# A change to a kernel

A Trainium2 kernel in raw Bass. Each change is traced through the code before it is run; then its result is given, and at the end why.

## The inputs

From the reference program:

~~~python
kernel_name = 'mk_macaron_d1_jaxref_r8_457fb9'
_drawn_inputs = setup_inputs
def setup_inputs(seed: int=0):
    np.random.seed(seed)
    _w = jnp.asarray
    def _L0_attn_setup():
        import jax, jax.numpy as jnp
        import numpy as np
        D_MODEL = 128
        NUM_HEADS = 16
        HEAD_DIM = D_MODEL // NUM_HEADS
        LN_EPS = 1e-05
        def _layernorm(x, gamma, beta):
            mu = jnp.mean(x, axis=-1, keepdims=True)
            var = jnp.mean(jnp.square(x - mu), axis=-1, keepdims=True)
            return (x - mu) * jax.lax.rsqrt(var + LN_EPS) * gamma + beta
        key = jax.random.key(seed)
        ks = jax.random.split(key, 7)
        B, S, D = (2, 256, D_MODEL)
        x = jax.random.normal(ks[0], (B, S, D), dtype=jnp.float32)
        lim1 = 1.0 / np.sqrt(D)
        W1 = jax.random.uniform(ks[1], (D, 4 * D), minval=-lim1, maxval=lim1, dtype=jnp.float32)
        b1 = jax.random.uniform(ks[2], (4 * D,), minval=-lim1, maxval=lim1, dtype=jnp.float32)
        W2 = jax.random.uniform(ks[3], (D, D), minval=-lim1, maxval=lim1, dtype=jnp.float32)
        b2 = jax.random.uniform(ks[4], (D,), minval=-lim1, maxval=lim1, dtype=jnp.float32)
        gamma = jnp.ones((D,), dtype=jnp.float32)
        beta = jnp.zeros((D,), dtype=jnp.float32)
        return {'x': x, 'W1': W1, 'b1': b1, 'W2': W2, 'b2': b2, 'gamma': gamma, 'beta': beta}
    _L0_attn_in = _L0_attn_setup()
    def _L0_ffn_setup():
        import jax, jax.numpy as jnp
        import numpy as np
        D_MODEL = 128
        D_FF = 512
        NUM_EXPERTS = 8
        TOP_K = 2
        B, S = (4, 512)
        key = jax.random.key(seed)
        ks = jax.random.split(key, 7)
        s_dm = 1.0 / np.sqrt(D_MODEL)
        s_ff = 1.0 / np.sqrt(D_FF)
        return {'x': jax.random.normal(ks[0], (B, S, D_MODEL), jnp.float32), 'router_w': jax.random.normal(ks[1], (D_MODEL, NUM_EXPERTS), jnp.float32) * s_dm, 'router_b': jnp.zeros((NUM_EXPERTS,), jnp.float32), 'w1': jax.random.normal(ks[2], (NUM_EXPERTS, D_MODEL, D_FF), jnp.float32) * s_dm, 'b1': jnp.zeros((NUM_EXPERTS, D_FF), jnp.float32), 'w2': jax.random.normal(ks[3], (NUM_EXPERTS, D_FF, D_MODEL), jnp.float32) * s_ff, 'b2': jnp.zeros((NUM_EXPERTS, D_MODEL), jnp.float32)}
    _L0_ffn_in = _L0_ffn_setup()
    _d = {'L0_attn_x': _L0_attn_in['x'], 'L0_attn_W1': _L0_attn_in['W1'], 'L0_attn_b1': _L0_attn_in['b1'], 'L0_attn_W2': _L0_attn_in['W2'], 'L0_attn_b2': _L0_attn_in['b2'], 'L0_attn_gamma': _L0_attn_in['gamma'], 'L0_attn_beta': _L0_attn_in['beta'], 'L0_ffn_router_w': _L0_ffn_in['router_w'], 'L0_ffn_router_b': _L0_ffn_in['router_b'], 'L0_ffn_w1': _L0_ffn_in['w1'], 'L0_ffn_b1': _L0_ffn_in['b1'], 'L0_ffn_w2': _L0_ffn_in['w2'], 'L0_ffn_b2': _L0_ffn_in['b2']}
    _x0 = _d['L0_attn_x']
    _d['L0_attn_x'] = jax.random.normal(jax.random.fold_in(jax.random.key(seed), 1), (8, 256, 128), dtype=_x0.dtype)
    del _x0
    return _d
def setup_inputs(seed=0):
    import zlib
    import numpy as np
    out = dict(_drawn_inputs(seed))
    spreads = {'L0_attn_gamma': (1.0, 0.2),
     'L0_attn_beta': (0.0, 0.1),
     'L0_ffn_router_b': (0.0, 0.1),
     'L0_ffn_b1': (0.0, 0.1),
     'L0_ffn_b2': (0.0, 0.1)}
    factors = {}
    for name, (base, spread) in spreads.items():
        noise = np.random.default_rng([zlib.crc32(name.encode()), seed]).standard_normal(out[name].shape)
        drawn = base * np.exp(spread * noise) if base else spread * noise
        out[name] = jnp.asarray(drawn.astype(out[name].dtype))
    for name, factor in factors.items():
        out[name] = (out[name] * factor).astype(out[name].dtype)
    return out
~~~

## The kernel

This version passes the check below. Parts that the changes do not touch are left out, as marked.

~~~python
from contextlib import ExitStack
import numpy as np
import concourse.bass as bass
from concourse import mybir
F32 = mybir.dt.float32
F32R = mybir.dt.float32r
F16 = mybir.dt.float16
BF16 = mybir.dt.bfloat16
I32 = mybir.dt.int32
U32 = mybir.dt.uint32
ALU = mybir.AluOpType
ACT = mybir.ActivationFunctionType
AX = mybir.AxisListType
P = 128
D = 128
BATCH, SEQ = 8, 256
TOKENS = BATCH * SEQ
TILES = TOKENS // P
TPB = SEQ // P
# ... lines 20 to 23 left out
EXPERTS, FF = 8, 512
CHUNKS = FF // P
TOPK = 2
SLOT_TILES = 40
# ... lines 28 to 34 left out
class Steps:
# ... lines 36 to 40 left out
    def settle(self):
        self.engine.wait_ge(self.semaphore, self.turn + self.count)
# ... lines 43 to 50 left out
def wait(engine, semaphore, value):
    if not isinstance(value, int) or value > 0:
        engine.wait_ge(semaphore, value)
def macaron(nc, x, W1, b1, W2, b2, gamma, beta, router_w, router_b, w1, fb1, w2, fb2, out):
    ctx = ExitStack()
    with ctx:
        def sb(name, shape, dt=F32):
            return ctx.enter_context(nc.sbuf_tensor(name, shape, dt))
# ... lines 59 to 61 left out
        y_rows = nc.dram_tensor("y_rows", [TOPK * TOKENS + SLOT_TILES * P, D], F32).ap()
        ident = sb("ident", [P, P])
        ones = sb("ones", [P, P])
        ones_h = sb("ones_h", [P, P], BF16)
        before = sb("before", [P, P], BF16)
        iota = sb("iota", [P, P])
        token_id = sb("token_id", [P, TILES])
        rank_of = sb("rank_of", [P, EXPERTS])
        spare_row = sb("spare_row", [P, SLOT_TILES])
        quarter = sb("quarter", [P, HG])
        ones8 = sb("ones8", [P, EXPERTS])
        records = sb("records", [P, EXPERTS, RECORD])
# ... lines 74 to 79 stand in the diff
        w_in_lo = sb("w_in_lo", [P, 4 * D], F32R)
        w_out = sb("w_out", [P, D])
        w_out_g = sb("w_out_g", [P, D])
        cols = sb("cols", [P, 6])
        beta_all = sb("beta_all", [P, P])
        yb_all = sb("yb_all", [P, D])
        spread = sb("spread", [P, 4, GROUPS, P], F32R)
        X = sb("X", [P, TILES, D])
# ... lines 88 to 93 stand in the diff
        weighed = sb("weighed", [P, TILES, EXPERTS])
        chosen_place = sb("chosen_place", [P, TOPK, TILES, EXPERTS])
        top = sb("top", [P, TOPK, TILES])
        first = sb("first", [P, TILES])
        half_gate = sb("half_gate", [P, TOPK, TILES])
        chosen = sb("chosen", [P, TILES, EXPERTS], BF16)
        running = sb("running", [P, 1 + EXPERTS * TILES])
        place = sb("place", [P, EXPERTS, TILES])
        n_int = sb("n_int", [P, EXPERTS], I32)
        n_tiles = sb("n_tiles", [P, EXPERTS])
        n_upto = sb("n_upto", [P, EXPERTS])
        base = sb("base", [P, EXPERTS])
        te_cmp = sb("te_cmp", [1, SLOT_TILES, EXPERTS])
        te_sum = sb("te_sum", [1, SLOT_TILES])
        tile_expert = sb("tile_expert", [1, SLOT_TILES], I32)
        slot_i = sb("slot_i", [P, TOPK * TILES], I32)
        slot_f = sb("slot_f", [P, TOPK * TILES])
        slot_lo_i = sb("slot_lo_i", [P, TOPK * TILES], I32)
        slot_hi_i = sb("slot_hi_i", [P, TOPK * TILES], I32)
        region = sb("region", [P, TILES * TOPK * D])
        YL = region[:].rearrange("p (t j d) -> p t j d", j=TOPK, d=D)
        A = region[:].rearrange("p (n j q) -> p n j q", j=HG, q=SEQ)
        halves, N = region[:].bitcast(F16), TOPK * TILES
        in_tile = halves[:, 0:N * P].rearrange("p (n s) -> p n s", n=N)
        tile_hot = halves[:, N * P:N * (P + SLOT_TILES)].rearrange("p (n s) -> p n s", n=N)
        tile_load = halves[:, N * (P + SLOT_TILES):N * (P + 3 * SLOT_TILES)].rearrange(
# ... lines 120 to 128 left out
        WB = sb("WB", [P, RING, RECORD])
        HT = sb("HT", [P, 2, CHUNKS, P])
        YG = sb("YG", [P, RING, D])
        XTr = HT[:].rearrange("p a c q -> p a (c q)")
        XA = sb("XA", [P, TPB, D])
# ... lines 134 to 138 left out
        uv_pre = sb("uv_pre", [P, TPB, 2 * D])
        U = sb("U", [P, TILES, D])
        XN = U
        VP = sb("VP", [P, 2, TPB, D + 32])
        KS = sb("KS", [P, 2, GROUPS, SEQ], F32R)
        QS = sb("QS", [P, GROUPS, SEQ])
        QM = sb("QM", [P, 2, GROUPS, HG, SEQ], F32R)
        AT = sb("AT", [P, GROUPS, SEQ])
        Z = sb("Z", [P, TPB, D])
        YT = sb("YT", [P, TPB, P])
        zst = sb("zst", [P, TPB, 6])
        z_sum = sb("z_sum", [P, TPB])
        z_diff = sb("z_diff", [P, TPB])
        z_var = sb("z_var", [P, TPB])
        z_half = sb("z_half", [P, TPB])
        z_step = sb("z_step", [P, TPB])
        z_rstd = sb("z_rstd", [P, TPB])
# ... lines 156 to 164 stand in the diff
        scattered = [sem(f"scattered{k}") for k in range(RING)]
        y_back = [sem(f"y_back{k}") for k in range(4)]
        w_loads = [sem(f"w_loads{k}") for k in range(2)]
        x_in = [sem(f"x_in{k}") for k in range(4)]
        made, loaded, bias_ps, bias_out, set_up, spread_zero, router_in = (
            S[n] for n in ("made", "loaded", "bias_ps", "bias_out", "set_up", "spread_zero", "router_in"))
        LOADS = 9
        MADE = 16
        x_t = x.rearrange("(t p) d -> p t d", p=P)
        out_t = out.rearrange("(t p) d -> p t d", p=P)
        R_B2, R_RB, R_UV, R_YB = 0, EXPERTS * D, EXPERTS * D + EXPERTS, EXPERTS * D + EXPERTS + 2 * D
        OWN_PER_PAIR = 2 * 17
        QTR = TILES // 4
        block = ctx.enter_context(nc.Block())
        @block.sync
        def _(sp):
            sp.dma_start(X[:, 0:QTR, :], x_t[:, 0:QTR, :]).then_inc(x_in[0], 16)
            sp.dma_start(rw[:], router_w).then_inc(router_in, 16)
            sp.dma_start(row[:, R_RB:R_UV], router_b.rearrange("(a e) -> a e", a=1)).then_inc(router_in, 16)
            for k in range(1, 4):
                sp.dma_start(X[:, k * QTR:(k + 1) * QTR, :], x_t[:, k * QTR:(k + 1) * QTR, :]).then_inc(x_in[k], 16)
            sp.wait_ge(x_in[3], 16)
# ... lines 187 to 189 left out
            def ffn(f):
                for c in range(4):
                    sp.wait_ge(S["xn_ready"], 4 * f + c + 1)
                    sp.dma_start(xn_rows[c * QTR * P:(c + 1) * QTR * P, :].rearrange("(t p) d -> p t d", p=P),
                                 XN[:, c * QTR:(c + 1) * QTR, :]).then_inc(S["stored_xn"], 16)
                for k in range(RING):
                    sp.wait_ge(scattered[k], 16 * (f + 1) * SLOT_TILES // RING)
                for c in range(4):
                    rows = y_rows[c * QTR * P * TOPK:(c + 1) * QTR * P * TOPK, :]
                    sp.dma_start(YL[:, c * QTR:(c + 1) * QTR, :, :],
                                 rows.rearrange("(t p j) d -> p t j d", p=P, j=TOPK)).then_inc(y_back[c], 16)
            ffn(0)
            ffn(1)
            for c in range(4):
                sp.wait_ge(S["x_out"], 4 + (c + 1))
                sp.dma_start(out_t[:, c * QTR:(c + 1) * QTR, :], X[:, c * QTR:(c + 1) * QTR, :]).then_inc(S["stored"], 16)
            sp.wait_ge(S["stored"], 64)
        @block.gpsimd
        def _(pool):
# ... lines 209 to 238 left out
            pool.tensor_copy(beta_all[:], cols[:, 1:2].to_broadcast([P, P])).then_inc(set_up, 1)
            pool.tensor_scalar(w_out_g[:], w_out[:], cols[:, 0:1], 1.0, ALU.mult, ALU.mult).then_inc(set_up, 1)
            pool.tensor_copy(w_in_hi[:], w_in[:]).then_inc(set_up, 1)
            pool.wait_ge(set_up, 3)
            pool.tensor_tensor(w_in_lo[:], w_in[:], w_in_hi[:].bitcast(F32), ALU.subtract).then_inc(set_up, 1)
# ... lines 244 to 251 left out
            def ffn(f):
                n0, r0 = f * SLOT_TILES, f * (SLOT_TILES // RING)
                def gather(s, k):
                    pool.wait_ge(S["src_staged"], s + (n0 + 1))
                    pool.sem_inc(S["passed"], 1)
                    pool.indirect_dma_start(XG[:, k, :], None, xn_rows,
                                            bass.IndirectOffsetOnAxis(ap=src_s[k][:], axis=0)).then_inc(gathered[k], 16)
                def scatter(s, k):
                    pool.wait_ge(S["y_ready"], s + (n0 + 1))
                    pool.sem_inc(S["passed"], 1)
# ... lines 262 to 276 left out
            def masks(b, par):
                for r in range(2):
                    pool.wait_ge(S["rep_out"], b * 4 + (r + 1))
                    if r == 0:
                        wait(pool, S["s_ps"], (b - 1) * 8)
                    pool.sem_inc(S["passed"], 1)
# ... lines 283 to 285 left out
                    last.then_inc(S["qm_ready"], 1)
            def prepare(b):
                wait(pool, S["xt_ps"], b)
                pool.sem_inc(S["passed"], 1)
                pool.tensor_copy(XA[:], XN[:, bass.ds(b * TPB, TPB), :]).then_inc(S["xa_ready"], 1)
            ffn(0)
            pool.wait_ge(S["xn_attn"], 1)
            prepare(0)
            pool.wait_ge(S["xn_attn"], 2)
            prepare(1)
            masks(0, 0)
            pool.tensor_tensor(X[:], X[:], yb_all[:].unsqueeze(1).to_broadcast([P, TILES, D]), ALU.add
                               ).then_inc(S["x_biased"], 1)
            prepare(2)
            masks(1, 1)
            with pool.Fori(1, BATCH // 2 - 1) as i:
                prepare(i * 2 + 1)
                masks(i * 2, 0)
                prepare(i * 2 + 2)
                masks(i * 2 + 1, 1)
            prepare(BATCH - 1)
            masks(BATCH - 2, 0)
            masks(BATCH - 1, 1)
            ffn(1)
        @block.tensor
# ... lines 311 to 354 stand in the diff
                mm.then_inc(S["map_ps"], 1)
                if f == 0:
                    pe.wait_ge(bias_out, 5)
                def turn(s, k, g):
                    pe.wait_ge(gathered[k], (g + (f * SLOT_TILES // RING + 1)) * 16)
                    wait(pe, S["xt_ready"], s + (n0 - 1))
                    pe.transpose(PS[:, k % 2, 0:P], XG[:, k, :], ident[:]).then_inc(S["xg_t_ps"], 1)
                def up(s, k):
                    pe.wait_ge(S["xt_ready"], s + (n0 + 1))
                    pe.wait_ge(S["w_staged"], s + (n0 + 1))
                    wait(pe, S["gelu_out"], (s + (n0 - 1)) * CHUNKS)
                    for c in range(CHUNKS):
                        mm = pe.matmul(PS[:, 2 + k % 2, c * P:(c + 1) * P], WB[:, k, C_W1 + c:C_W1 + FF:CHUNKS],
                                       XT[:, k, :], start=True, stop=True)
                    mm.then_inc(S["up_ps"], 1)
                def down(s, k):
                    wait(pe, S["y_ready"], s + (n0 - 1))
                    for c in range(CHUNKS):
                        pe.wait_ge(S["gelu_out"], (s + n0) * CHUNKS + (c + 1))
                        mm = pe.matmul(PS[:, 4 + k % 2, 0:D], HT[:, k % 2, c, :],
                                       WB[:, k, C_W2 + c * D:C_W2 + (c + 1) * D],
                                       start=(c == 0), stop=(c == CHUNKS - 1))
                    mm.then_inc(S["down_ps"], 1)
# ... lines 378 to 391 left out
            def project(b, part):
                if part == "turn":
                    pe.wait_ge(S["xa_ready"], b + 1)
                    if isinstance(b, int) and b < 3:
                        wait(pe, S["rep_out"], 4 * (b - 1) + 3)
                    else:
                        pe.wait_ge(S["yt_out"], b - 2)
                    for t in range(TPB):
                        mm = pe.transpose(PS[:, 5, t * P:(t + 1) * P], XA[:, t, :], ident[:])
                    mm.then_inc(S["xt_ps"], 1)
                elif part == "qk":
                    pe.wait_ge(S["xt_split"], b + 1)
                    if isinstance(b, int) and b < 3:
                        wait(pe, S["rep_out"], 4 * b)
                    else:
                        pe.wait_ge(S["y_out"], b - 2)
                    for c in range(2):
                        q = slice((2 + c) * D, (3 + c) * D)
                        for n, (w, m) in enumerate(((w_in_hi, xt_hi), (w_in_hi, xt_lo), (w_in_lo, xt_hi))):
                            mm = pe.matmul(PS[:, 4, c * SEQ:(c + 1) * SEQ], w[:, q], m[:], start=(n == 0), stop=(n == 2))
                    mm.then_inc(S["qk_ps"], 1)
                else:
                    pe.wait_ge(S["rep_out"], b * 4 + 1)
                    wait(pe, S["z_gated"], b * 2 - 2)
                    for t in range(TPB):
                        q = slice(t * P, (t + 1) * P)
                        for n, (m, w) in enumerate(((xt_hi, w_in_hi), (xt_lo, w_in_hi), (xt_hi, w_in_lo))):
                            mm = pe.matmul(PS[:, 4, t * 2 * D:(t + 1) * 2 * D], m[:, q], w[:, 0:2 * D],
                                           start=(n == 0), stop=(n == 2))
                    mm.then_inc(S["uv_ps"], 1)
            def replicate(b, r):
                c, bank = r // 2, (4, 5, 5, 4)[r]
                if r == 0:
                    pe.wait_ge(S["qk_split"], b + 1)
                elif r == 1:
                    wait(pe, S["z_gated"], b * 2 - 3)
                elif r == 2:
                    pe.wait_ge(S["rep_out"], b * 4 + 2)
                else:
                    pe.wait_ge(S["uv_biased"], b + 1)
                for h in range(2):
# ... lines 433 to 435 left out
                    mm = pe.matmul(PS[:, bank, h * SEQ:(h + 1) * SEQ], spread[:, 2 * c + 1, g, :], qk_lo[:, c, :],
                                   start=False, stop=True)
                mm.then_inc(S["rep_ps"], 1)
            def scores(b, par, n):
                g, kt = n // 2, n % 2
                if n % 4 == 0:
                    pe.wait_ge(S["qm_ready"], b * 2 + (n // 4 + 1))
                    pe.wait_ge(S["rep_out"], b * 4 + (n // 4 + 3))
                wait(pe, S["s_act"], b * 8 + (n - 1))
                for h in range(2):
                    mm = pe.matmul(PS[:, 2 * (n % 2) + h, :], KS[:, par, g, kt * P:(kt + 1) * P],
                                   QM[:, par, g, 2 * h:2 * h + 2, :].rearrange("p j q -> p (j q)"),
                                   start=True, stop=True)
                mm.then_inc(S["s_ps"], 1)
            def attend(b, par, g):
                pe.wait_ge(S["uv_act"], b + 1)
                if g % 2 == 0:
                    wait(pe, S["at_out"], b * 2 + (g // 2 - 1))
                pe.wait_ge(S["s_act"], b * 8 + (2 * g + 2))
                for kt in range(TPB):
                    for j in range(HG):
                        h = (HG * g + j) * HD
                        mm = pe.matmul(PS[32 * j:32 * j + 32, 6 + g // 2, (g % 2) * SEQ:(g % 2 + 1) * SEQ],
                                       VP[:, par, kt, h:h + 32], A[:, (2 * g + kt) % 4, j, :],
                                       start=(kt == 0), stop=(kt == TPB - 1), tile_position=(0, 32 * j))
                mm.then_inc(S["av_ps"], 1)
            def back(b, t):
# ... lines 463 to 466 left out
                elif t == 0:
                    pe.wait_ge(S["xt_split"], b + 3)
                else:
                    pe.wait_ge(S["rep_out"], b * 4 + 9)
                for g in range(GROUPS):
                    mm = pe.transpose(PS[:, 5 - t, g * P:(g + 1) * P], AT[:, g, t * P:(t + 1) * P], ident[:])
                mm.then_inc(S["z_ps"], 1)
            def output(b, part):
                if part == "turn":
                    pe.wait_ge(S["z_centred"], b + 1)
                    if not isinstance(b, int) or b < BATCH - 2:
                        pe.wait_ge(S["rep_out"], b * 4 + 11)
                    for t in range(TPB):
                        mm = pe.transpose(PS[:, 5, t * P:(t + 1) * P], Z[:, t, :], ident[:])
                    mm.then_inc(S["yt_ps"], 1)
                else:
                    pe.wait_ge(S["yt_out"], b + 1)
                    if not isinstance(b, int) or b < BATCH - 2:
                        pe.wait_ge(S["rep_out"], b * 4 + 12)
                    for t in range(TPB):
                        mm = pe.matmul(PS[:, 4, t * D:(t + 1) * D], YT[:, t, :], w_out_g[:], start=True, stop=True)
                    mm.then_inc(S["y_ps"], 1)
# ... lines 489 to 524 left out
            def attention():
                pe.wait_ge(S["y_ready"], SLOT_TILES)
                pe.wait_ge(S["gelu_out"], SLOT_TILES * CHUNKS)
# ... lines 528 to 535 left out
                project(1, "turn")
                project(1, "qk")
                step(0, 0, older=False)
                step(1, 1)
                with pe.Fori(1, BATCH // 2 - 1) as i:
                    step(i * 2, 0)
                    step(i * 2 + 1, 1)
                step(BATCH - 2, 0, newer=1)
# ... lines 544 to 553 stand in the diff
        @block.scalar
        def _(act):
            act.dma_start(row[:, R_B2:R_RB], fb2.rearrange("(a e) d -> a (e d)", a=1)).then_inc(loaded, 16)
            act.dma_start(row[:, R_UV:R_YB], b1[0:2 * D].rearrange("(a e) -> a e", a=1)).then_inc(loaded, 16)
            act.dma_start(row[:, R_YB:R_YB + D], b2.rearrange("(a e) -> a e", a=1)).then_inc(loaded, 16)
            act.dma_start(cols[:, 0:1], gamma.rearrange("(p a) -> p a", a=1)).then_inc(loaded, 16)
            act.dma_start(cols[:, 1:2], beta.rearrange("(p a) -> p a", a=1)).then_inc(loaded, 16)
            for c in (2, 3):
                act.dma_start(cols[:, 2 + c:3 + c],
                              b1[c * D:(c + 1) * D].rearrange("(p a) -> p a", a=1)).then_inc(loaded, 16)
# ... lines 564 to 577 stand in the diff
                                 PS[:, h, :].rearrange("p (e d) -> p e d", d=D)).then_inc(bias_out, 1)
# ... lines 579 to 586 stand in the diff
                    for c in range(CHUNKS):
                        act.activation(HT[:, k % 2, c, :], PS[:, 2 + k % 2, c * P:(c + 1) * P], ACT.Gelu,
                                       bias=WB[:, k, C_B1 + c:C_B1 + c + 1]).then_inc(S["gelu_out"], 1)
                for k in range(RING):
                    gelu(k, k)
                with act.Fori(1, SLOT_TILES // RING) as g:
                    for k in range(RING):
                        gelu(g * RING + k, k)
            def silu_scores(b, n):
                act.wait_ge(S["s_ps"], b * 8 + (n + 1))
                if n % 2 == 0:
                    wait(act, S["av_ps"], b * 4 + (n // 2 - 1))
                act.activation(A[:, n % 4, :, :].rearrange("p j q -> p (j q)"),
                               PS[:, 2 * (n % 2):2 * (n % 2) + 2, :].rearrange("p a q -> p (a q)"),
                               ACT.Silu).then_inc(S["s_act"], 1)
            def silu_qk(b):
                act.wait_ge(S["qk_ps"], b + 1)
                wait(act, S["qk_split"], b)
                for c in range(2):
                    a = act.activation(QK[:, c, :], PS[:, 4, c * SEQ:(c + 1) * SEQ], ACT.Silu, bias=cols[:, 4 + c:5 + c])
                a.then_inc(S["qk_act"], 1)
            def silu_uv(b, par):
                act.wait_ge(S["uv_biased"], b + 1)
                wait(act, S["av_ps"], (b - 1) * 4)
                act.activation(U[:, bass.ds(b * TPB, TPB), :], uv_pre[:, :, 0:D], ACT.Silu)
                act.activation(VP[:, par, :, 0:D], uv_pre[:, :, D:2 * D], ACT.Silu).then_inc(S["uv_act"], 1)
            def copy_keys(b, par, r):
                act.wait_ge(S["rep_ps"], b * 4 + (r + 1))
                wait(act, S["s_ps"], (b - 1) * 8)
                act.copy(KS[:, par, 2 * (r - 2):2 * (r - 1), :],
                         PS[:, 7 - r, :].rearrange("p (g q) -> p g q", g=2)).then_inc(S["rep_out"], 1)
# ... lines 618 to 646 left out
        def _(dve):
            own = Steps(dve, S["dve_own"])
            link = own.done
            def ln_coefficients(st, mu, rs, w):
                dve.tensor_tensor(w[1], st[:, :, 2], st[:, :, 5], ALU.add)
                dve.tensor_tensor(mu, st[:, :, 1], st[:, :, 4], ALU.add)
                link(dve.tensor_tensor(w[0], st[:, :, 1], st[:, :, 4], ALU.subtract))
                dve.tensor_scalar(w[1], w[1], 1.0 / D, EPS, ALU.mult, ALU.add)
                dve.tensor_scalar(mu, mu, 0.5, None, ALU.mult)
                link(dve.scalar_tensor_tensor(out=w[0], in0=w[0], scalar=0.25, in1=w[0], op0=ALU.mult, op1=ALU.mult))
                link(dve.tensor_tensor(w[1], w[1], w[0], ALU.add))
                dve.tensor_scalar(w[3], w[1], -0.5, None, ALU.mult)
                link(dve.tensor_scalar(rs.bitcast(I32), w[1].bitcast(I32), -0.5, float(RSQRT_SEED), ALU.mult, ALU.add))
                for _ in range(NEWTON):
                    link(dve.tensor_tensor(w[2], rs, rs, ALU.mult))
                    link(dve.tensor_tensor(w[2], w[2], w[3], ALU.mult))
                    link(dve.scalar_tensor_tensor(out=rs, in0=w[2], scalar=1.5, in1=rs, op0=ALU.add, op1=ALU.mult))
            def tile_stats(t):
                return dve.bn_stats(stats[:, t, :], X[:, t, :])
            def coefficients():
                ln_coefficients(stats[:], mean[:], rstd[:], [w[:] for w in scr])
            def normalize_rows(first_t, end_t):
                for t in range(first_t, end_t):
                    n = dve.tensor_scalar(XN[:, t, :], X[:, t, :], mean[:, t:t + 1], rstd[:, t:t + 1],
                                          ALU.subtract, ALU.mult)
# ... lines 672 to 693 stand in the diff
                    link(dve.tensor_tensor(weighed[:], LG[:],
                                           top[:, j, :].unsqueeze(2).to_broadcast([P, TILES, EXPERTS]), ALU.is_equal))
                    link(dve.tensor_tensor(weighed[:], weighed[:], ranks, ALU.mult))
                    link(dve.tensor_reduce(first[:], weighed[:], AX.X, ALU.max))
                    link(dve.tensor_tensor(one_hot[:, j, :, :], ranks,
                                           first[:].unsqueeze(2).to_broadcast([P, TILES, EXPERTS]), ALU.is_equal))
                    if j == 0:
                        link(dve.scalar_tensor_tensor(out=LG[:], in0=one_hot[:, 0, :, :], scalar=-3.0e38, in1=LG[:],
                                                      op0=ALU.mult, op1=ALU.add))
                dve.tensor_tensor(scr[0][:], top[:, 1, :], top[:, 0, :], ALU.subtract).then_inc(S["tops_diff"], 1)
                dve.tensor_tensor(chosen[:], one_hot[:, 0, :, :], one_hot[:, 1, :, :], ALU.add).then_inc(S["chosen_made"], 1)
                dve.wait_ge(S["counts_ps"], f + 1)
                link(dve.tensor_tensor_scan(running[:, 1:], ones[:], PS[:, 7, 0:P], 0.0, ALU.mult, ALU.add))
                upto = running[:, 1:].rearrange("p (e t) -> p e t", t=TILES)
                earlier = running[:, 0:EXPERTS * TILES].rearrange("p (e t) -> p e t", t=TILES)
                ahead = PS[:, 6, 0:P].rearrange("p (e t) -> p e t", t=TILES)
                dve.tensor_tensor(place[:], earlier, ahead, ALU.add)
                link(dve.scalar_tensor_tensor(out=n_int[:], in0=upto[:, :, TILES - 1], scalar=float(P - 1),
                                              in1=earlier[:, :, 0], op0=ALU.add, op1=ALU.subtract))
                link(dve.tensor_scalar(n_int[:], n_int[:], 7, None, ALU.logical_shift_right))
                link(dve.tensor_copy(n_tiles[:], n_int[:]))
                link(dve.tensor_tensor_scan(n_upto[:], ones8[:], n_tiles[:], 0.0, ALU.mult, ALU.add))
                link(dve.tensor_tensor(base[:], n_upto[:], n_tiles[:], ALU.subtract))
                link(dve.scalar_tensor_tensor(out=base[:], in0=base[:], scalar=float(P), in1=earlier[:, :, 0],
                                              op0=ALU.mult, op1=ALU.subtract))
                link(dve.tensor_tensor(place[:], place[:], base[:].unsqueeze(2).to_broadcast([P, EXPERTS, TILES]), ALU.add))
                link(dve.tensor_tensor(chosen_place[:], one_hot[:], place[:].rearrange("p e t -> p t e").unsqueeze(1)
                                       .to_broadcast([P, TOPK, TILES, EXPERTS]), ALU.mult))
                link(dve.tensor_reduce(slot_f[:], chosen_place[:].rearrange("p j t e -> p (j t) e"), AX.X, ALU.add))
                link(dve.tensor_copy(slot_i[:], slot_f[:]))
                dve.tensor_scalar(slot_lo_i[:], slot_i[:], P - 1, None, ALU.bitwise_and)
                link(dve.tensor_scalar(slot_hi_i[:], slot_i[:], 7, None, ALU.logical_shift_right))
                N = TOPK * TILES
                link(dve.tensor_tensor(tile_hot, iota[:, 0:SLOT_TILES].unsqueeze(1).to_broadcast([P, N, SLOT_TILES]),
# ... lines 728 to 738 stand in the diff
                link(dve.tensor_scalar(half_gate[:, 0, :], scr[3][:], 0.5, None, ALU.mult))
                link(dve.tensor_tensor(half_gate[:, 1, :], half_gate[:, 0, :], scr[1][:], ALU.mult))
                link(dve.tensor_tensor(te_cmp[:], iota[0:1, 0:SLOT_TILES].unsqueeze(2).to_broadcast([1, SLOT_TILES, EXPERTS]),
                                       n_upto[0:1, :].unsqueeze(1).to_broadcast([1, SLOT_TILES, EXPERTS]), ALU.is_ge))
                link(dve.tensor_reduce(te_sum[:], te_cmp[:], AX.X, ALU.add))
                link(dve.tensor_scalar(tile_expert[:], te_sum[:], float(EXPERTS - 1), None, ALU.min))
                dve.wait_ge(S["map_ps"], f + 1)
                link(dve.tensor_copy(slot_map[:], PS[:, 5, 0:2 * SLOT_TILES].rearrange("p (a s) -> p a s", a=2)))
                link(dve.tensor_copy(src_row[:], slot_map[:, 0, :]))
                link(dve.tensor_scalar(dst_f[:], slot_map[:, 1, :], 0.0, None, ALU.is_equal))
                link(dve.tensor_tensor(dst_f[:], dst_f[:], spare_row[:], ALU.mult))
                link(dve.scalar_tensor_tensor(out=dst_f[:], in0=dst_f[:], scalar=-1.0, in1=slot_map[:, 1, :],
                                              op0=ALU.add, op1=ALU.add))
                link(dve.scalar_tensor_tensor(out=dst_row[:], in0=slot_map[:, 0, :], scalar=float(TOPK), in1=dst_f[:],
                                              op0=ALU.mult, op1=ALU.add))
                def stage_src(s, k):
                    wait(dve, S["xg_t_ps"], s + (n0 - 3))
                    dve.tensor_copy(src_s[k][:], src_row[:, bass.ds(s, 1)]).then_inc(S["src_staged"], 1)
                def stage_weights(s, k):
                    wait(dve, S["y_ready"], s + (n0 - 3))
# ... lines 759 to 761 left out
                def evacuate_x(s, k):
                    dve.wait_ge(S["xg_t_ps"], s + (n0 + 1))
                    wait(dve, S["up_ps"], s + (n0 - 3))
                    dve.tensor_copy(XT[:, k, :], PS[:, k % 2, 0:P]).then_inc(S["xt_ready"], 1)
                def evacuate_y(s, k, g):
                    wait(dve, scattered[k], (g + f * (SLOT_TILES // RING)) * 16)
                    dve.tensor_copy(dst_s[k][:], dst_row[:, bass.ds(s, 1)]).then_inc(S["dst_staged"], 1)
                    dve.wait_ge(S["down_ps"], s + (n0 + 1))
                    dve.wait_ge(S["w_staged"], s + (n0 + 1))
                    dve.tensor_tensor(YG[:, k, :], PS[:, 4 + k % 2, 0:D], WB[:, k, C_B2:RECORD], ALU.add
# ... lines 772 to 775 left out
                            stage_src(g * RING + k + AHEAD, (k + AHEAD) % RING)
                        if not (is_last and k + 2 >= RING):
                            evacuate_x(g * RING + k + 2, (k + 2) % RING)
                        evacuate_y(g * RING + k, k, g)
                        if not (is_last and k + 3 >= RING):
                            stage_weights(g * RING + k + 3, (k + 3) % RING)
                for s in range(RING):
                    stage_src(s, s)
                if f == 0:
                    for k in range(2):
                        dve.wait_ge(w_loads[k], 32 - 16 * k)
                for s in range(3):
                    stage_weights(s, s)
                for s in range(2):
                    evacuate_x(s, s)
                    if s + RING < AHEAD:
                        stage_src(s + RING, s)
                group(0)
                with dve.Fori(1, SLOT_TILES // RING - 2) as g:
                    group(g)
                group(SLOT_TILES // RING - 2, before_last=True)
                group(SLOT_TILES // RING - 1, is_last=True)
                if f == 0:
                    dve.wait_ge(loaded, 16 * LOADS)
                for c in range(4):
                    dve.wait_ge(y_back[c], (f + 1) * 16)
                    for j in range(TOPK):
                        for t in range(c * QTR, (c + 1) * QTR):
                            n = dve.scalar_tensor_tensor(out=X[:, t, :], in0=YL[:, t, j, :], scalar=half_gate[:, j, t:t + 1],
                                                         in1=X[:, t, :], op0=ALU.mult, op1=ALU.add)
                        if j == 0:
                            link(n)
                    n.then_inc(S["x_out"], 1)
                    if f == 0:
                        dve.wait_ge(S["x_out"], c + 1)
# ... lines 811 to 817 left out
            def split_x(b):
                dve.wait_ge(S["xt_ps"], b + 1)
                wait(dve, S["uv_ps"], b)
                link(dve.tensor_copy(xt_hi[:], PS[:, 5, 0:SEQ]))
                dve.tensor_tensor(xt_lo[:], PS[:, 5, 0:SEQ], xt_hi[:].bitcast(F32), ALU.subtract).then_inc(S["xt_split"], 1)
            def split_qk_high(b):
                dve.wait_ge(S["qk_act"], b + 1)
                wait(dve, S["rep_ps"], b * 4)
                own.mark(dve.tensor_copy(qk_hi[:], QK[:]))
            def split_qk_low(b):
                own.settle()
                dve.tensor_tensor(qk_lo[:], QK[:], qk_hi[:].bitcast(F32), ALU.subtract).then_inc(S["qk_split"], 1)
            def bias_uv(b):
                dve.wait_ge(S["uv_ps"], b + 1)
                wait(dve, S["uv_act"], b)
                dve.tensor_tensor(uv_pre[:], PS[:, 4, :].rearrange("p (t d) -> p t d", t=TPB),
                                  uvb_all[:].unsqueeze(1).to_broadcast([P, TPB, 2 * D]), ALU.add).then_inc(S["uv_biased"], 1)
            def copy_queries(b, r):
                dve.wait_ge(S["rep_ps"], b * 4 + (r + 1))
                wait(dve, S["qm_ready"], b * 2 + (r - 1))
                dve.tensor_copy(QS[:, 2 * r:2 * r + 2, :], PS[:, 4 + r, :].rearrange("p (g q) -> p g q", g=2)
                                ).then_inc(S["rep_out"], 1)
            def copy_heads(b, h):
                dve.wait_ge(S["av_ps"], b * 4 + (2 * h + 2))
                wait(dve, S["z_ps"], b * 2)
                dve.tensor_copy(AT[:, 2 * h:2 * h + 2, :], PS[:, 6 + h, :].rearrange("p (g q) -> p g q", g=2)
                                ).then_inc(S["at_out"], 1)
            def gate(b, t):
                dve.wait_ge(S["z_ps"], b * 2 + (t + 1))
                if t == 0:
                    wait(dve, S["yt_ps"], b)
                heads = PS[:, 5 - t, :].rearrange("p (h r) -> p h r", r=32)[:, :, 0:HD]
                u = U[:, bass.ds(b * TPB + t, 1), :].rearrange("p a (h r) -> p (a h) r", r=HD)
                dve.scalar_tensor_tensor(out=Z[:, t, :].rearrange("p (h r) -> p h r", r=HD), in0=heads,
                                         scalar=0.5 / SEQ, in1=u, op0=ALU.mult, op1=ALU.mult).then_inc(S["z_gated"], 1)
# ... lines 853 to 887 left out
            def copy_yt(b):
                dve.wait_ge(S["yt_ps"], b + 1)
                wait(dve, S["y_ps"], b)
                dve.tensor_copy(YT[:], PS[:, 5, 0:SEQ].rearrange("p (t d) -> p t d", t=TPB)).then_inc(S["yt_out"], 1)
            def copy_y(b):
                dve.wait_ge(S["y_ps"], b + 1)
                dve.tensor_copy(Y[:], PS[:, 4, 0:TPB * D].rearrange("p (t d) -> p t d", t=TPB)).then_inc(S["y_out"], 1)
            def add_y(b):
                own.settle()
                dve.wait_ge(S["y_out"], b + 1)
                dve.wait_ge(S["x_biased"], 1)
# ... lines 899 to 960 left out
            def attention():
                split_x(0)
                normalize_rows(TPB, TILES)
# ... lines 964 to 971 left out
                step(0, older=False, root=False)
                step(1, root=False)
                with dve.Fori(0, BATCH // 2 - 2) as i:
                    own.enter(i, OWN_PER_PAIR)
                    step(i * 2 + 2)
                    step(i * 2 + 3)
                own.leave(BATCH // 2 - 2)
# ... lines 979 to 984 stand in the diff
                z_stats(b)
                root()
                add_y(b - 1)
                z_sums()
                z_centre()
# ... lines 990 to 999 stand in the diff
            ffn(1)
INPUTS = ["L0_attn_x", "L0_attn_W1", "L0_attn_b1", "L0_attn_W2", "L0_attn_b2", "L0_attn_gamma", "L0_attn_beta",
          "L0_ffn_router_w", "L0_ffn_router_b", "L0_ffn_w1", "L0_ffn_b1", "L0_ffn_w2", "L0_ffn_b2"]
def kernel(**inputs):
    import concourse.bacc as bacc
    from concourse.bass_utils import run_bass_kernel_spmd
    nc = bacc.Bacc("TRN2", target_bir_lowering=False, num_devices=1)
# ... lines 1007 to 1016 left out
    return result.results[0]["out"].reshape(BATCH, SEQ, D)
~~~

## The check

Each version is built for the chip and then run in the instruction-level simulator with its race detector on. The run must end, and the outputs must be finite and agree with the reference within bounds. A version can fail by a data race, a semaphore race, a deadlock, NaN or inf, wrong values, a read of memory that it has not written, or a refusal by the build. The simulator fills memory that was never written with NaN and refuses most reads of bytes that still belong to an earlier tile.

## Change 1, to the kernel above

~~~diff
--- before.py
+++ after.py
@@ -74,6 +74,7 @@
         row = sb("row", [1, EXPERTS * D + EXPERTS + 2 * D + D])
         rw = sb("rw", [P, EXPERTS])
         rb_all = sb("rb_all", [P, EXPERTS])
+        rw_sum = sb("rw_sum", [P, EXPERTS])
         uvb_all = sb("uvb_all", [P, 2 * D])
         w_in = sb("w_in", [P, 4 * D])
         w_in_hi = sb("w_in_hi", [P, 4 * D], F32R)
@@ -88,6 +89,7 @@
         stats = sb("stats", [P, TILES, 6])
         mean = sb("mean", [P, TILES])
         rstd = sb("rstd", [P, TILES])
+        shift = sb("shift", [P, TILES])
         scr = [sb(f"scr{i}", [P, TILES]) for i in range(5)]
         LG = sb("LG", [P, TILES, EXPERTS])
         one_hot = sb("one_hot", [P, TOPK, TILES, EXPERTS])
@@ -156,9 +158,9 @@
         Y = sb("Y", [P, TPB, D])
         PS = ctx.enter_context(nc.psum_tensor("PS", [P, 8, 512], F32))
         names = """made passed loaded router_in  bias_ps bias_out set_up spread_zero dve_own
-            ln_x xn_ready xn_t_ps xn_t logits_ps tops_diff exp_top chosen_made counts_ps
+            ln_x xn_ready x_t_ps x_t_out logits_ps tops_diff exp_top chosen_made counts_ps
             load_made map_ps src_staged xg_t_ps xt_ready w_staged up_ps gelu_out down_ps y_ready y_loaded
-            dst_staged x_out xn_attn xa_ready x_biased xt_ps xt_split qk_ps qk_act uv_ps uv_biased uv_act qk_split rep_ps rep_out qm_ready
+            dst_staged x_out x_final ln_ready xn_attn xa_ready x_biased xt_ps xt_split qk_ps qk_act uv_ps uv_biased uv_act qk_split rep_ps rep_out qm_ready
             s_ps s_act av_ps at_out z_ps z_gated z_centred yt_ps yt_out y_ps y_out stored stored_xn""".split()
         S = {n: sem(n) for n in names}
         gathered = [sem(f"gathered{k}") for k in range(RING)]
@@ -311,44 +313,55 @@
         def _(pe):
             pe.wait_ge(made, MADE)
             pe.wait_ge(router_in, 32)
-            pe.matmul(PS[:, 3, 0:EXPERTS], ones[0:1, :], row[:, R_RB:R_UV], start=True, stop=True).then_inc(bias_ps, 1)
+            pe.matmul(PS[:, 2, 0:EXPERTS], ones[0:1, :], row[:, R_RB:R_UV], start=True, stop=True)
+            pe.matmul(PS[:, 2, EXPERTS:2 * EXPERTS], ones[:], rw[:], start=True, stop=True).then_inc(bias_ps, 1)
             def biases():
                 pe.wait_ge(loaded, 16 * LOADS)
-                pe.wait_ge(S["xn_t"], 4)
+                pe.wait_ge(S["x_t_out"], 4)
                 for h in range(2):
                     pe.matmul(PS[:, h, :], ones[0:1, :], row[:, 512 * h:512 * h + 512],
                               start=True, stop=True).then_inc(bias_ps, 1)
+                pe.wait_ge(bias_out, 1)
                 pe.matmul(PS[:, 2, 0:2 * D], ones[0:1, :], row[:, R_UV:R_YB], start=True, stop=True)
                 pe.wait_ge(set_up, 1)
                 pe.matmul(PS[:, 2, 2 * D:3 * D], beta_all[:], w_out[:], start=True, stop=False)
                 pe.matmul(PS[:, 2, 2 * D:3 * D], ones[0:1, :], row[:, R_YB:R_YB + D], start=False, stop=True
                           ).then_inc(bias_ps, 1)
+            def turn_rows(f, c):
+                if f == 0:
+                    pe.wait_ge(x_in[c], 16)
+                else:
+                    pe.wait_ge(S["x_final"], 1 if c < 3 else 2)
+                wait(pe, S["x_t_out"], 4 * f + c - 1)
+                for k in range(QTR):
+                    mm = pe.transpose(PS[:, c % 2, k * P:(k + 1) * P], X[:, c * QTR + k, :], ident[:])
+                mm.then_inc(S["x_t_ps"], 1)
+            def router_products(f, c):
+                pe.wait_ge(S["x_t_out"], 4 * f + c + 1)
+                for k in range(QTR):
+                    t = c * QTR + k
+                    mm = pe.matmul(PS[:, 3, t * EXPERTS:(t + 1) * EXPERTS], XTr[:, c % 2, k * P:(k + 1) * P], rw[:],
+                                   start=True, stop=True)
+                mm.then_inc(S["logits_ps"], 1)
             def ffn(f):
                 n0 = f * SLOT_TILES
-                def turn_rows(c):
-                    pe.wait_ge(S["xn_ready"], 4 * f + c + 1)
-                    wait(pe, S["xn_t"], 4 * f + c - 1)
-                    for k in range(QTR):
-                        mm = pe.transpose(PS[:, c % 2, k * P:(k + 1) * P], XN[:, c * QTR + k, :], ident[:])
-                    mm.then_inc(S["xn_t_ps"], 1)
-                turn_rows(0)
-                for c in range(4):
-                    if c < 3:
-                        turn_rows(c + 1)
-                    pe.wait_ge(S["xn_t"], 4 * f + c + 1)
-                    for k in range(QTR):
-                        t = c * QTR + k
-                        mm = pe.matmul(PS[:, 4, t * EXPERTS:(t + 1) * EXPERTS], XTr[:, c % 2, k * P:(k + 1) * P], rw[:],
-                                       start=True, stop=True)
-                    mm.then_inc(S["logits_ps"], 1)
                 if f == 0:
+                    turn_rows(0, 0)
+                    for c in range(3):
+                        turn_rows(0, c + 1)
+                        router_products(0, c)
+                    router_products(0, 3)
                     biases()
+                else:
+                    turn_rows(1, 3)
+                    router_products(1, 3)
                 pe.wait_ge(S["chosen_made"], f + 1)
                 every = chosen[:].rearrange("p t e -> p e t")
                 pe.matmul(PS[:, 6, 0:P], before[:], every, start=True, stop=True)
                 pe.matmul(PS[:, 7, 0:P], ones_h[:], every, start=True, stop=True).then_inc(S["counts_ps"], 1)
-                pe.wait_ge(S["load_made"], f + 1)
                 for n in range(TOPK * TILES):
+                    if n % TILES == 0:
+                        pe.wait_ge(S["load_made"], TOPK * f + n // TILES + 1)
                     mm = pe.matmul(PS[:, 5, 0:2 * SLOT_TILES], in_tile[:, n, :],
                                    tile_load[:, n, :, :].rearrange("p a s -> p (a s)"),
                                    start=(n == 0), stop=(n == TOPK * TILES - 1))
@@ -544,10 +557,17 @@
                 step(BATCH - 1, 1, newer=0)
                 b = BATCH - 1
                 attend(b, 1, 3)
+                pe.wait_ge(S["s_act"], 8 * BATCH)
+                turn_rows(1, 0)
                 back(b, 0)
                 back(b, 1)
+                turn_rows(1, 1)
+                router_products(1, 0)
+                turn_rows(1, 2)
                 output(b, "turn")
+                router_products(1, 1)
                 output(b, "out")
+                router_products(1, 2)
             ffn(0)
             attention()
             ffn(1)
@@ -564,14 +584,15 @@
             act.dma_start(w_in[:], W1).then_inc(loaded, 16)
             act.dma_start(w_out[:], W2).then_inc(loaded, 16)
             act.wait_ge(bias_ps, 1)
-            act.copy(rb_all[:], PS[:, 3, 0:EXPERTS]).then_inc(bias_out, 1)
+            act.copy(rb_all[:], PS[:, 2, 0:EXPERTS])
+            act.copy(rw_sum[:], PS[:, 2, EXPERTS:2 * EXPERTS]).then_inc(bias_out, 1)
             def ffn(f):
                 n0 = f * SLOT_TILES
                 for c in range(4):
-                    act.wait_ge(S["xn_t_ps"], 4 * f + c + 1)
+                    act.wait_ge(S["x_t_ps"], 4 * f + c + 1)
                     wait(act, S["logits_ps"], 4 * f + c - 1)
-                    act.copy(XTr[:, c % 2, :], PS[:, c % 2, :]).then_inc(S["xn_t"], 1)
-                if f == 0:
+                    act.copy(XTr[:, c % 2, :], PS[:, c % 2, :]).then_inc(S["x_t_out"], 1)
+                def copy_biases():
                     for h in range(2):
                         act.wait_ge(bias_ps, h + 2)
                         act.copy(records[:, 4 * h:4 * h + 4, C_B2:RECORD],
@@ -579,8 +600,16 @@
                     act.wait_ge(bias_ps, 4)
                     act.copy(uvb_all[:], PS[:, 2, 0:2 * D]).then_inc(bias_out, 1)
                     act.copy(yb_all[:], PS[:, 2, 2 * D:3 * D]).then_inc(bias_out, 1)
+                act.wait_ge(S["ln_ready"], f + 1)
+                for c in range(4):
+                    for t in range(c * QTR, (c + 1) * QTR):
+                        a = act.activation(XN[:, t, :], X[:, t, :], ACT.Identity, scale=rstd[:, t:t + 1],
+                                           bias=shift[:, t:t + 1])
+                    a.then_inc(S["xn_ready"], 1)
                 act.wait_ge(S["tops_diff"], f + 1)
                 act.activation(scr[1][:], scr[0][:], ACT.Exp).then_inc(S["exp_top"], 1)
+                if f == 0:
+                    copy_biases()
                 def gelu(s, k):
                     wait(act, S["down_ps"], s + (n0 - 1))
                     act.wait_ge(S["up_ps"], s + (n0 + 1))
@@ -672,22 +701,26 @@
                 n.then_inc(S["xn_attn"], 1)
             def ffn(f):
                 n0 = f * SLOT_TILES
-                for t in range(TILES):
-                    if f == 0 and t % QTR == 0:
-                        dve.wait_ge(x_in[t // QTR], 16)
-                    n = tile_stats(t)
-                link(n)
+                if f == 0:
+                    for t in range(TILES):
+                        if t % QTR == 0:
+                            dve.wait_ge(x_in[t // QTR], 16)
+                        n = tile_stats(t)
+                    link(n)
                 coefficients()
-                for c in range(4):
-                    for t in range(c * QTR, (c + 1) * QTR):
-                        n = dve.tensor_scalar(XN[:, t, :], X[:, t, :], mean[:, t:t + 1], rstd[:, t:t + 1],
-                                              ALU.subtract, ALU.mult)
-                    n.then_inc(S["xn_ready"], 1)
+                dve.scalar_tensor_tensor(out=shift[:], in0=mean[:], scalar=-1.0, in1=rstd[:], op0=ALU.mult,
+                                         op1=ALU.mult).then_inc(S["ln_ready"], 1)
+                dve.wait_ge(S["ln_ready"], f + 1)
                 dve.wait_ge(S["logits_ps"], 4 * (f + 1))
                 if f == 0:
                     dve.wait_ge(bias_out, 1)
-                link(dve.tensor_tensor(LG[:], PS[:, 4, 0:TILES * EXPERTS].rearrange("p (t e) -> p t e", e=EXPERTS),
-                                       rb_all[:].unsqueeze(1).to_broadcast([P, TILES, EXPERTS]), ALU.add))
+                by_tile = [P, TILES, EXPERTS]
+                dve.tensor_tensor(LG[:], PS[:, 3, 0:TILES * EXPERTS].rearrange("p (t e) -> p t e", e=EXPERTS),
+                                  rstd[:].unsqueeze(2).to_broadcast(by_tile), ALU.mult)
+                link(dve.tensor_tensor(weighed[:], rw_sum[:].unsqueeze(1).to_broadcast(by_tile),
+                                       shift[:].unsqueeze(2).to_broadcast(by_tile), ALU.mult))
+                link(dve.tensor_tensor(weighed[:], weighed[:], rb_all[:].unsqueeze(1).to_broadcast(by_tile), ALU.add))
+                link(dve.tensor_tensor(LG[:], LG[:], weighed[:], ALU.add))
                 ranks = rank_of[:].unsqueeze(1).to_broadcast([P, TILES, EXPERTS])
                 for j in range(TOPK):
                     link(dve.tensor_reduce(top[:, j, :], LG[:], AX.X, ALU.max))
@@ -728,11 +761,12 @@
                                        slot_hi_i[:].unsqueeze(2).to_broadcast([P, N, SLOT_TILES]), ALU.is_equal))
                 for j in range(TOPK):
                     q = slice(j * TILES, (j + 1) * TILES)
-                    link(dve.tensor_tensor(tile_load[:, q, 0, :], tile_hot[:, q, :],
-                                           token_id[:].unsqueeze(2).to_broadcast([P, TILES, SLOT_TILES]), ALU.mult))
-                    link(dve.tensor_scalar(tile_load[:, q, 1, :], tile_hot[:, q, :], float(j + 1), None, ALU.mult))
-                dve.tensor_tensor(in_tile, iota[:].unsqueeze(1).to_broadcast([P, N, P]),
-                                  slot_lo_i[:].unsqueeze(2).to_broadcast([P, N, P]), ALU.is_equal).then_inc(S["load_made"], 1)
+                    dve.tensor_tensor(tile_load[:, q, 0, :], tile_hot[:, q, :],
+                                      token_id[:].unsqueeze(2).to_broadcast([P, TILES, SLOT_TILES]), ALU.mult)
+                    dve.tensor_scalar(tile_load[:, q, 1, :], tile_hot[:, q, :], float(j + 1), None, ALU.mult)
+                    dve.tensor_tensor(in_tile[:, q, :], iota[:].unsqueeze(1).to_broadcast([P, TILES, P]),
+                                      slot_lo_i[:, q].unsqueeze(2).to_broadcast([P, TILES, P]), ALU.is_equal
+                                      ).then_inc(S["load_made"], 1)
                 dve.wait_ge(S["exp_top"], f + 1)
                 link(dve.tensor_scalar(scr[2][:], scr[1][:], 1.0, None, ALU.add))
                 link(dve.reciprocal(scr[3][:], scr[2][:]))
@@ -979,6 +1013,8 @@
                 step(BATCH - 2, newer=1)
                 step(BATCH - 1, newer=0)
                 b = BATCH - 1
+                own.settle()
+                dve.sem_inc(S["x_final"], 1)
                 copy_heads(b, 1)
                 gate(b, 0)
                 gate(b, 1)
@@ -990,10 +1026,16 @@
                 z_variance()
                 root_seed()
                 copy_yt(b)
+                for t in range(TILES - 2 * TPB):
+                    tile_stats(t)
                 root()
                 copy_y(b)
                 add_y(b)
                 own.settle()
+                dve.sem_inc(S["x_final"], 1)
+                for t in range(TILES - 2 * TPB, TILES):
+                    n = tile_stats(t)
+                link(n)
             dve.wait_ge(made, MADE)
             ffn(0)
             attention()
~~~

### Trace

1. Hunks in order.
 - Buffers: `rw_sum` [P,8] and `shift` [P,16] are added, 96 bytes per partition.
 - Semaphores: `xn_t_ps`, `xn_t` become `x_t_ps`, `x_t_out`; `x_final` and `ln_ready` are new.
 - Tensor: the router bias moves to bank 2, with a column-sum product `ones.T @ rw`; router products move from bank 4 to bank 3 and read transposed X instead of XN; `load_made` counts 2 per ffn.
 - Tensor attention tail: the second ffn's `turn_rows(1, 0..2)` and products 0..2 are interleaved with the last block.
 - Scalar: two bias copies; XN is produced here by Identity activation; `copy_biases` moves after Exp.
 - Vector: statistics of f=1 move into the tail; XN loop is replaced by `shift`; logits are corrected algebraically; `tile_load` and `in_tile` are made by halves.
 - Vector tail: two `sem_inc` on `x_final`, with `tile_stats` for 12 and 4 tiles.

2. Algebra. LN gives (x−mean)·rstd, so logits = rstd·(x·rw) − mean·rstd·sum(rw) + rb. The code forms `LG = PS*rstd`, `weighed = rw_sum*shift`, then adds `rb_all`, then sums. `ones[:]` as lhsT [P,P] with `rw` [P,8] gives column sums on every partition. XN = X·rstd + shift matches. Rounding changes slightly; near-ties in top-2 could shift, but the products stay fp32 and x has mean near 0, so cancellation is small in the first ffn. Gamma and beta are absent from the old XN too. Values hold.

3. Bank 2 at start. Two matmuls with start=True write columns 0:8 and 8:16. The second clears bits, not data, and the Trainium skill's PSUM page says so; neither accumulates. `bias_ps` is incremented on the second; matmuls complete in program order. The scalar copies wait `bias_ps >= 1`; `bias_out` rises on the second copy. Does the first copy complete by then? ScalarE is strict FIFO, so in-order completion is plausible; the vector reader of `rb_all` waits `bias_out >= 1`. The original relied on last-of-several increments, for example `silu_uv` incrementing only on its second activation while U is read elsewhere. That closes with the FIFO statement.
 The biases rewrite bank 2 after `pe.wait_ge(bias_out, 1)`. The `rw_sum` copy has read the bank by then.

4. Deadlock in ffn(0). Scalar does 4 XTr copies on `x_t_ps`, gated by `logits_ps`: c=2 waits 1, c=3 waits 2. Tensor order: turn 0, turn 1, prod 0, turn 2, prod 1, turn 3, prod 2, prod 3. turn c waits `x_t_out >= c-1`: turn 2 waits 1, turn 3 waits 2. Bank c%2 free: turn 2 writes bank 0, which copy 0 read. Fine. Prod c waits `x_t_out >= c+1`; XTr[c%2] is overwritten by copy c, waiting prod c−2. All orderly.
 Tensor then runs biases: banks 0 and 1 wait `x_t_out >= 4`, so copies are done; bank 2 waits `bias_out`. Then it waits `chosen_made`, from vector. Vector needs `logits_ps 4`, `bias_out 1`. No cycle. Scalar waits `ln_ready`, then `tops_diff`, Exp, then `copy_biases`, which wait `bias_ps` 2..4; tensor issued those after `loaded` and `set_up >= 1`. `pe.wait_ge(bias_out, 5)` after map: total = 1 + 2 + 2 = 5. Map matmuls come before that wait, and `load_made` needs vector only. Vector waits `exp_top` after `load_made`, then `map_ps`. Fine.

5. `set_up >= 1` for `beta_all`: pool's increments are unordered with others? Unchanged lines, printed before and after alike. Banks 6, 7, 5 in counts and map are unaffected.

6. Does XN writing in ffn(0) race with anything? XN = U. `ln_ready` increments after `shift`; `rstd` comes from linked ops before it in `coefficients`, whose last `link` the vector itself waited for; `done` presumably waits. Activation reads X: loaded under `x_in`. Scalar waits `ln_ready`, issued after vector waited all four `x_in`. Ordered transitively. The sync store waits `xn_ready >= 4f+c+1`; increments from one engine.
 In f=1, U's readers are the `gate` calls of vector (before `coefficients`) so `ln_ready 2` covers them. The pool `prepare` readers of XN finished before `xt_ps`. The f=0 XN stores to DRAM finished long before.

7. X in f=1: XN reads all of X after `ln_ready = 2`, after `add_y(b)`, `own.settle()` and stats. Next writer of X is the final `x_out` accumulation in vector ffn(1). It writes X after `y_back`, which needs scatters, gathers and hence stored xn, hence scalar's reads. Tensor's transposes of X precede `logits_ps`, awaited by vector. Closed.

8. `x_final` value 1: vector does `own.settle()` after `step(BATCH-1)` and then `sem_inc`. Rows needed: turn_rows 0..2 cover tiles 0..11, blocks 0..5. Which `add_y` calls have run? The tail printed has `add_y(b - 1)`, block 6, after this point and `add_y(b)`, block 7. Is block 5 added inside `step(BATCH - 1, newer=0)`? `add_y(b-1)` in the tail adds b=6, so step(7) should add 5 by the same pattern. Blocks 6, 7 are tiles 12..15, turn_rows(1,3), which wait 2. Consistent: `TILES - 2*TPB` = 12.
 Does the settle cover block 5's add? `own.mark` keeps the latest count, and settle waits turn + count; `add_y` itself ends with a mark presumably, in an omitted line; the passing code calls `own.settle()` after `add_y(b)` before reading X. Settle waits the total count, so marked earlier operations are covered.
 After `own.leave`, turn/count restored; omitted.

9. `dve.sem_inc` is a sequencer operation, and the Trainium skill's PSUM page warns that such an increment does not wait for engine completion. Here it follows `own.settle()`, a wait on the add's completion, so order is kept. The pool's `sem_inc(S["passed"], 1)` also stands behind waits, but no engine waits on `passed`.

10. Vector tail: `tile_stats(t)` for 0..11 writes `stats`. `stats` is read by which others? z uses `zst`. Reads X tiles 0..11, settled. Does the pending bias `x_biased` add touch X? `add_y` waits it. Unlinked stats followed by `link(n)` of the last: is in-order completion enough? The f=0 loop uses the same shape with a single `link(n)` over 16. The vector page's stale-read hazard is closed by a wait on the later op completing in a strict FIFO.
 Does link's increment in the tail agree with own's turn accounting? Outside loops, `own.leave` leaves a constant base. `OWN_PER_PAIR` is 34 for loop bodies only; no loop is altered. But ffn group loops contain no own link, apparently.
 One f=0 link remains and one appears in the tail, same total.

11. Tensor tail banks. `turn_rows(1, 0)` writes bank 0 after `s_act >= 64`, i.e. all 8·8 score activations done, so banks 0..3 are drained. turn 1 writes bank 1; products write bank 3. `wait(x_t_out, 4f+c-1)`: c=0 waits 3, already met; c=1 waits 4; c=2 waits 5. Turn 2 needs copy 0 of f=1 by scalar. Has scalar reached ffn(1)? Its attention ends after the last silu_scores, none of which waits on later tensor work: keys and uv precede. Then copy for c=0 waits `x_t_ps >= 5`, `logits_ps >= 3`. Copy 1 waits 4; copy 2 waits `logits_ps 5`, from product 0. Tensor order: turn 0, backs, turn 1, prod 0 (x_t_out 5), turn 2 (x_t_out 5), output turn, prod 1 (6), output out, prod 2 (x_t_out 7). Copy 2 waits prod 0 and turn 2, both issued. Fine. In ffn(1): turn 3 waits `x_final 2` and `x_t_out 6`; then prod 3 waits 8. Copy 3 waits `logits_ps 6`.
 The last turn waits vector's add_y(b), needing `y_ps` from output "out", already issued. No cycle.
 Before: `turn_rows(1,0)` waits `x_final 1`, whose vector prefix is `step(7, newer=0)`. Then `copy_heads(b,1)` follows the increment, needing `av_ps` of attend 3, already issued. Does vector's step(7) need tensor work after that point? Attend(7,3) was last, and back/output (7) come later, serving the tail calls. Closed.

12. XTr aliases HT. Its f=1 writes, now earlier, follow f=0's last down products: attention begins after `y_ready`. No attention use of HT is printed. Gelu in f=1 writes HT after `up_ps`, following `chosen_made`, after products. Closed.
 XTr in f=0 used HT alike.

13. `region` alias: A, YL, `in_tile`, `tile_hot`, `tile_load`. Vector writes `tile_hot` in ffn(1) after `logits_ps 8`. Attend's reads of A precede by tensor order. Closed.
 Halves: `load_made` on the `in_tile` half only; `tile_load` writes come earlier in strict FIFO. Waits: n=0 needs 2f+1, n=16 needs 2f+2; last values 3 and 4. `tile_hot` is linked above; `slot_lo_i` precedes that link.
 These `load_made` increments replace linked ones; later vector links change count only uniformly, by 4 per ffn, with `Steps` counting itself.

14. PSUM bank conflicts between products in bank 3 and up-projection banks 2, 3 in f=0: up begins after `chosen_made`, after vector's LG read, which precedes by links. In f=0, `copy_biases` reads bank 2 and banks 0, 1 while tensor writes 6, 7, 5; turn waits bias_out 5. Vector reads bank 3 while scalar reads bank 2. Separate.
 In f=1, product 0 in bank 3 against score reads: `s_act` 64 closes. Vector reading 3 waits `logits_ps 8`.

15. LG written unlinked, then two links on `weighed`, then `LG+weighed`. The later waits cover the earlier LG write by FIFO completion. `weighed` in PSUM? No: SBUF; only one PSUM input in LG. `rstd`, `shift`: shift waited by `ln_ready`. Is the write of `mean`, `rstd`, `shift` in f=1 racing f=0 scalar reads? Those completed before `xn_ready`, then the gathers. Attention's `normalize_rows` uses `mean`/`rstd` after f=0. Ordered, though vector waiting on scalar there is through `exp_top`, after the Identity activations.

16. Forecast. The riskiest access is the early `turn_rows(1, c)` read of X, closed by `own.settle()` before `dve.sem_inc(S["x_final"], 1)` provided step(7) adds block 5, as `add_y(b - 1)` implies. The unprinted step body leaves some doubt, and the reshaped logits carry a small tie risk. No fault appears in the printed lines; a pass is expected.

Verdict before the run: it passes the check (chance of passing: 80 in 100).

### Result

The version failed with a data race.

~~~text
RaceCondition: Single-core race (core 0)
READ(records) without proper synchronization with prior op WRITE(records) which is Activation instruction #33, but this READ is only synchronized with Activation instructions through #32.
Prior Instruction I-2354 : ACT TensorCopy wait:S[bias_ps]>=2 out=[dt.float32@records_set+1028:[[9248, 128], [1156, 4], [1, 128]]] in=[dt.float32@PS_set:[[4096, 128], [1, 512]]]  update:S[bias_out]++1
Current Instruction I-2983 : DVE TensorCopy out=[dt.float32@WB_set:[[4624, 128], [1, 1156]]] in=[dt.float32@records_set:R[DVE_tmp_2988][[9248, 128], [1, 1156]]]  update:S[w_staged]++1
~~~

## Trying a fix

The message says that Vector's I-2983, a `w_staged` copy, reads `records` while known to follow Activation instructions only through #32; the write is Activation #33, I-2354, the first half of `copy_biases()`. Formerly both bias copies preceded Exp, so Vector's `dve.wait_ge(S["exp_top"], f + 1)` also covered them. The change puts `copy_biases()` behind the Exp that increments `exp_top`. Vector's remaining printed waits before the first `stage_weights` are `map_ps` and `w_loads`; Tensor's wait for `bias_out` 5 comes after its `map_ps` increment, so that adds nothing. A repair must make Vector wait for both copies, counts 2 and 3. Count 5 also restores the order for `uvb_all` and `yb_all`. Beside `w_loads` the wait keeps the copies behind Exp, as the change intends.

~~~diff
--- before.py
+++ after.py
@@ -819,4 +819,5 @@
                     for k in range(2):
                         dve.wait_ge(w_loads[k], 32 - 16 * k)
+                    dve.wait_ge(bias_out, 5)
                 for s in range(3):
                     stage_weights(s, s)
~~~

The five increments of `bias_out` come from Scalar in order, so count 5 puts all bias copies before the first staging read. No cycle appears: Tensor issues the bias products before its `chosen_made` wait, and Scalar copies them before any gelu. No count changes. The remaining risk is a second race in the attention tail, behind the first one, chiefly in the early reads of X, which rest on left-out step lines. Chance of passing: 87 in 100.

The patched version passed the check.

The pass confirms that Vector lacked a wait on the bias copies, and the wait cures that; the patched version was not run on a chip. Count 3 would cover `records`. For `uvb_all` and `yb_all`, "also restores the order" says too much: `pe.wait_ge(bias_out, 5)` before the first `turn` still ordered their later readers. Count 5 gives up only Vector's first weight staging overlapping those two copies. No other printed place needs mending.

## Why change 1 failed

The deciding rule comes from the message and from the Trainium skill's architecture overview: engines run in parallel and are ordered only through semaphores. A wait on the increment of a compute instruction covers the compute that the incrementing engine issued before it, not its DMAs still in flight and not what it does next. Until the change, the position of the copies in front of the Exp protected these lines. The hazard is real on a chip, since stale bias could reach `WB`; whether timing would hide it was not tried.

The trace in hindsight. Step 4 went wrong. It listed "Scalar waits `ln_ready`, then `tops_diff`, Exp, then `copy_biases`" and "Vector waits `exp_top`", then tested only for a cycle. It never asked who reads `records`. Step 14 saw only the PSUM side of `copy_biases` and the tensor wait on `bias_out`.

The printed code shows the need: `copy_biases` writes the C_B2 columns of `records`, and `evacuate_y` adds `WB[:, k, C_B2:RECORD]`, which `stage_weights` has to fill after those copies. The copy out of `records` itself stands in left-out lines; the message shows it as I-2983. The patched version supplies that wait.

Step 13 also miscounts. Four links go from the `tile_load` loop, but the logits correction goes from one link to three, so these hunks change the count by minus two per ffn. This did not cause the result. Step 16 carried the gap of step 4 into its forecast of a pass, which was wrong.

To carry over. When a write is moved past an instruction whose semaphore increment other engines wait on, list every later access to its bytes, read or write, that was ordered only through that increment, and check that each is still ordered after the moved write, directly or through another engine.
